# A change to a kernel

A Trainium2 kernel in raw Bass. Each change is traced through the code before it is run; then its result is given, and at the end why.

## The inputs

From the reference program:

~~~python
kernel_name = 'mk_prb_d1_jaxref_r8_2b400a'
_drawn_inputs = setup_inputs
def setup_inputs(seed: int=0):
    np.random.seed(seed)
    _w = jnp.asarray
    def _L0_attn_setup():
        import jax, jax.numpy as jnp
        import numpy as np
        B, S, D, H, F = (4, 1024, 128, 16, 64)
        DK = D // H
        EPS = 1e-06
        def _heads(x, W, b):
            y = jnp.einsum('bsd,de->bse', x, W) + b
            return y.reshape(x.shape[0], x.shape[1], H, DK).transpose(0, 2, 1, 3)
        key = jax.random.key(seed)
        ks = jax.random.split(key, 6)
        scale = 1.0 / np.sqrt(D)
        x = jax.random.normal(ks[0], (B, S, D), dtype=jnp.float32)
        Wq = jax.random.normal(ks[1], (D, D), dtype=jnp.float32) * scale
        Wk = jax.random.normal(ks[2], (D, D), dtype=jnp.float32) * scale
        Wv = jax.random.normal(ks[3], (D, D), dtype=jnp.float32) * scale
        Wo = jax.random.normal(ks[4], (D, D), dtype=jnp.float32) * scale
        rw = jax.random.normal(ks[5], (H, DK, F), dtype=jnp.float32) / np.sqrt(DK)
        zb = jnp.zeros((D,), dtype=jnp.float32)
        return {'x': x, 'Wq': Wq, 'bq': zb, 'Wk': Wk, 'bk': zb, 'Wv': Wv, 'bv': zb, 'Wo': Wo, 'bo': zb, 'rw': rw}
    _L0_attn_in = _L0_attn_setup()
    def _L0_ffn_setup():
        import jax, jax.numpy as jnp
        import numpy as np
        E, H, I = (8, 128, 512)
        B, S = (4, 256)
        key = jax.random.key(seed)
        k0, k1, k2, k3 = jax.random.split(key, 4)
        s = 0.02
        return {'hidden_states': jax.random.normal(k0, (B, S, H), dtype=jnp.float32), 'w1': jax.random.normal(k1, (E, H, I), dtype=jnp.float32) * s, 'b1': jnp.zeros((E, I), dtype=jnp.float32), 'w2': jax.random.normal(k2, (E, I, H), dtype=jnp.float32) * s, 'b2': jnp.zeros((E, H), dtype=jnp.float32), 'wr': jax.random.normal(k3, (H, E), dtype=jnp.float32) * s, 'br': jnp.zeros((E,), dtype=jnp.float32)}
    _L0_ffn_in = _L0_ffn_setup()
    _d = {'L0_attn_x': _L0_attn_in['x'], 'L0_attn_Wq': _L0_attn_in['Wq'], 'L0_attn_bq': _L0_attn_in['bq'], 'L0_attn_Wk': _L0_attn_in['Wk'], 'L0_attn_bk': _L0_attn_in['bk'], 'L0_attn_Wv': _L0_attn_in['Wv'], 'L0_attn_bv': _L0_attn_in['bv'], 'L0_attn_Wo': _L0_attn_in['Wo'], 'L0_attn_bo': _L0_attn_in['bo'], 'L0_attn_rw': _L0_attn_in['rw'], 'L0_ffn_w1': _L0_ffn_in['w1'], 'L0_ffn_b1': _L0_ffn_in['b1'], 'L0_ffn_w2': _L0_ffn_in['w2'], 'L0_ffn_b2': _L0_ffn_in['b2'], 'L0_ffn_wr': _L0_ffn_in['wr'], 'L0_ffn_br': _L0_ffn_in['br']}
    _x0 = _d['L0_attn_x']
    _d['L0_attn_x'] = jax.random.normal(jax.random.fold_in(jax.random.key(seed), 1), (16, 256, 128), dtype=_x0.dtype)
    del _x0
    return _d
def setup_inputs(seed=0):
    import zlib
    import numpy as np
    out = dict(_drawn_inputs(seed))
    spreads = {'L0_attn_bq': (0.0, 0.8),
     'L0_attn_bk': (0.0, 0.8),
     'L0_attn_bv': (0.0, 0.1),
     'L0_attn_bo': (0.0, 0.1),
     'L0_ffn_b1': (0.0, 0.636),
     'L0_ffn_b2': (0.0, 0.1),
     'L0_ffn_br': (0.0, 0.1)}
    factors = {}
    for name, (base, spread) in spreads.items():
        noise = np.random.default_rng([zlib.crc32(name.encode()), seed]).standard_normal(out[name].shape)
        drawn = base * np.exp(spread * noise) if base else spread * noise
        out[name] = jnp.asarray(drawn.astype(out[name].dtype))
    for name, factor in factors.items():
        out[name] = (out[name] * factor).astype(out[name].dtype)
    return out
~~~

## The kernel

This version passes the check below. Parts that the changes do not touch are left out, as marked.

~~~python
from contextlib import ExitStack
import concourse.bass as bass
from concourse import mybir
F32 = mybir.dt.float32
F32R = mybir.dt.float32r
BF16 = mybir.dt.bfloat16
I32 = mybir.dt.int32
ALU = mybir.AluOpType
ACT = mybir.ActivationFunctionType
AX = mybir.AxisListType
P = 128
D = 128
NBATCH, S = 16, 256
K = S // P
TILES = NBATCH * K
ROWS = NBATCH * S
H, DK, F = 16, 8, 64
G = 4
GH = H // G
GD = GH * DK
NC = H * F // P
HD = D // NC
E, I = 8, 512
IB = I // P
SLOTS = TILES + E - 1
XW = D + 2
CB = 2
CT = CB * K
CN = CB * S
CHUNKS = NBATCH // CB
VW = D + E
RT = 8
MERGED = 11
LATE = NBATCH - MERGED
AHEAD = 8
SLOT_RING = 10
Y_RING = 8
W1_RING = 4
X_RING = 4
H_RING = 4
HID = 3
REGS = 3
EARLY = 4
EARLY_X = {1: range(K * MERGED, K * MERGED + 3), 2: range(K * MERGED + 3, K * MERGED + 6), 3: range(K * MERGED + 6, TILES)}
NORM = [2] + [3] * (CHUNKS - 1)
COMP2 = D * E // P
BP = (2 * D + E) // E
CW = COMP2 + E
RW = 2 * XW
WX = I + IB
LN_EPS = 1e-5
EPS = 1e-6
def build(nc, x, Wq, bq, Wk, bk, Wv, bv, Wo, bo, rw, w1, b1, w2, b2, wr, br, out):
    ctx = ExitStack()
    with ctx:
        def sb(name, shape, dt):
            return ctx.enter_context(nc.sbuf_tensor(name, shape, dt))
        def sem(name):
            return ctx.enter_context(nc.semaphore(name))
        def strided(ap, dims):
            return bass.AP(ap.tensor, ap.offset, [list(ap.ap[0])] + [list(d) for d in dims])
        sorted_r = nc.dram_tensor("sorted_r", [SLOTS * P, RW], F32, kind="Internal").ap()
        w1x = nc.dram_tensor("w1x", [E * P, WX], F32, kind="Internal").ap()
        halves = sorted_r.rearrange("q (h w) -> (q h) w", h=2)
        ident = sb("ident", [P, P], F32)
        before = sb("before", [P, P], BF16)
# ... lines 67 to 80 left out
        ln_eps = sb("ln_eps", [P, 1], F32)
# ... lines 82 to 94 left out
        v_all = sb("v_all", [P, TILES, VW], F32)
# ... lines 96 to 110 left out
        warm = sb("warm", [P, 1], F32)
# ... lines 112 to 119 left out
        earlier = sb("earlier", [P, E, TILES], BF16)
# ... lines 121 to 124 left out
        first_slot = sb("first_slot", [P, E], F32)
        place_a = sb("place_a", [P, E, TILES], F32)
        place_b = sb("place_b", [P, E, TILES], F32)
        place_f = sb("place_f", [P, TILES], F32)
        place_i = sb("place_i", [P, TILES], I32)
        place_x = sb("place_x", [P, TILES], I32)
        place_r = sb("place_r", [P, TILES], I32)
        slot_no_i = sb("slot_no_i", [P, SLOTS], I32)
        slot_no = sb("slot_no", [P, SLOTS], F32)
        passed = sb("passed", [P, SLOTS, E], F32)
        expert_f = sb("expert_f", [P, SLOTS], F32)
        expert_no = sb("expert_no", [P, SLOTS], I32)
        gate_d = sb("gate_d", [P, TILES], F32)
        gate_e = sb("gate_e", [P, TILES], F32)
        gate_s = sb("gate_s", [P, TILES], F32)
        slot_rows = [sb(f"slot_rows{u}", [P, RW], F32) for u in range(SLOT_RING)]
        w1_slot = [sb(f"w1_slot{u}", [P, WX], F32) for u in range(W1_RING)]
        xsT = [sb(f"xsT{u}", [P, P], F32) for u in range(X_RING)]
        hidden_T = [q_all[:, u * I:(u + 1) * I] for u in range(H_RING)]
        y_sb = [k_all[:, u * D:(u + 1) * D] for u in range(Y_RING)]
        feat = [ctx.enter_context(nc.psum_tensor(f"feat{n}", [P, 1024], F32)) for n in range(2)]
        kv_ps_t = ctx.enter_context(nc.psum_tensor("kv_bank", [P, 512], F32))
        kt_ps_t = ctx.enter_context(nc.psum_tensor("kt_bank", [P, 512], F32))
        o_ps_t = ctx.enter_context(nc.psum_tensor("o_bank", [P, 512], F32))
        w_ps_t = ctx.enter_context(nc.psum_tensor("w_bank", [P, 512], F32))
        xnT_bank = [kv_ps_t[:, :], kt_ps_t[:, :]]
        q_bank = [feat[n][:, 0:CN] for n in range(2)]
        k_bank = [feat[n][:, CN:2 * CN] for n in range(2)]
        v_bank = [t[:, 0:K * VW].rearrange("p (k n) -> p k n", k=K) for t in (o_ps_t, w_ps_t)]
        rank_bank = w_ps_t[:, 0:E * TILES].rearrange("p (e t) -> p e t", e=E)
        count_bank = w_ps_t[:, E * TILES:E * TILES + E]
        kv_bank = kv_ps_t[:, 0:2 * (P + 1)].rearrange("p (a n) -> p a n", a=2)
        o_bank, kt_bank, wo_bank = o_ps_t[:, :], kt_ps_t[:, :], w_ps_t[:, 0:K * D]
        b1_bank = w_ps_t[:, 512 - E * IB:512]
        hid_bank = [feat[0][:, 0:I], feat[0][:, I:2 * I], feat[1][:, 0:I]]
        xsT_bank = [kv_ps_t[:, 0:P], feat[1][:, I:I + P]]
        y_bank = [o_ps_t[:, 0:D], kt_ps_t[:, 0:D]]
        zeroed = sem("zeroed")
        ones_made = sem("ones_made")
        eps_ready = sem("eps_ready")
        consts_ready = sem("consts_ready")
        rank_ready = sem("rank_ready")
        mask_ready = sem("mask_ready")
# ... lines 168 to 178 left out
        v_ps, v_saved = sem("v_ps"), sem("v_saved")
        v_spread = sem("v_spread")
        route, spread = sem("route"), sem("spread")
        counted, gate_in, gate_exp, placed = sem("counted"), sem("gate_in"), sem("gate_exp"), sem("placed")
        x_moved, r_moved = sem("x_moved"), sem("r_moved")
        kf_ps, qf_ps, kv_ps, turn_ps = sem("kf_ps"), sem("qf_ps"), sem("kv_ps"), sem("turn_ps")
        o_ps, pkT_ps, wo_ps = sem("o_ps"), sem("pkT_ps"), sem("wo_ps")
        k_act, k_dve, q_act, q_dve = sem("k_act"), sem("k_dve"), sem("q_act"), sem("q_dve")
        kv_ready, bias_ready, ka_ready, pk_ready = sem("kv_ready"), sem("bias_ready"), sem("ka_ready"), sem("pk_ready")
        inv_ready, tok_ready = sem("inv_ready"), sem("tok_ready")
        r_ready = sem("r_ready")
        slot_in = [sem(f"slot_in{u}") for u in range(SLOT_RING)]
        r_in = [sem(f"r_in{u}") for u in range(AHEAD)]
        w1_in = [sem(f"w1_in{u}") for u in range(W1_RING)]
        xsT_ps, xsT_ready = sem("xsT_ps"), sem("xsT_ready")
        hid_ps, hid_ready = sem("hid_ps"), sem("hid_ready")
        y_ps, y_gated, y_ready = sem("y_ps"), sem("y_gated"), sem("y_ready")
        y_out = [sem(f"y_out{u}") for u in range(Y_RING)]
        x_b = x.rearrange("b (p k) d -> b p (k d)", k=K)
        out_rows = out.rearrange("b s d -> (b s) d")
        def due(eng, s, n):
            if n > 0:
                eng.wait_ge(s, n)
        block = ctx.enter_context(nc.Block())
        @block.sync
        def _(sp):
            def load_x(c):
                sp.dma_start(x_all[:, CB * c:CB * (c + 1), :],
                             x_b[CB * c:CB * (c + 1)].rearrange("b p n -> p b n")).then_inc(x_in[c], 16)
            load_x(0)
# ... lines 209 to 226 left out
            sp.dma_start(sorted_r.rearrange("(j p) w -> p j w", p=P),
                         strided(ones_f[:, :], [(0, SLOTS), (1, RW)])).then_inc(filled, 16)
            sp.dma_start(w1x[:, 0:I], w1.rearrange("e p n -> (e p) n")).then_inc(w1x_in, 16)
            sp.dma_start(w2_sb[:, :].rearrange("p (e a d) -> p e a d", e=E, a=IB),
                         w2.rearrange("e (a p) d -> p e a d", p=P)).then_inc(w2_in, 16)
            sp.wait_ge(zeroed, 4)
# ... lines 233 to 237 left out
            sp.dma_start(w1x[:, I:WX].rearrange("(e p) a -> p e a", p=P),
                         b1_T[:, :].rearrange("p (e a) -> p e a", a=IB)).then_inc(w1x_in, 16)
            w1_reg = [sp.alloc_register(f"w1_of{n}") for n in range(2)]
            def load_w1(j):
                sp.reg_load(w1_reg[j % 2], expert_no[0:1, j:j + 1])
                e = sp.snap(w1_reg[j % 2], min_val=0, max_val=E - 1)
                due(sp, hid_ps, j - W1_RING + 1)
                due(sp, hid_ready, IB * (j - W1_RING + 1))
                sp.dma_start(w1_slot[j % W1_RING][:, :], w1x[bass.ds(e * P, P), :]).then_inc(w1_in[j % W1_RING], 16)
            def load_x_part(j):
                sp.dma_start(slot_rows[j][:, 0:XW], sorted_r[j * P:(j + 1) * P, 0:XW]).then_inc(slot_in[j], 16)
            def load_r_part(j):
                sp.dma_start(slot_rows[j][:, XW:RW], sorted_r[j * P:(j + 1) * P, XW:RW]).then_inc(r_in[j], 16)
            def load_slot(j):
                u = j % SLOT_RING
                due(sp, y_out[(j - SLOT_RING) % Y_RING], 16 * ((j - SLOT_RING) // Y_RING + 1))
                sp.dma_start(slot_rows[u][:, :], sorted_r[j * P:(j + 1) * P, :]).then_inc(slot_in[u], 16)
            sp.wait_ge(w1x_in, 32)
            sp.wait_ge(placed, 3)
            for j in range(W1_RING):
                load_w1(j)
            sp.wait_ge(x_moved, 16 * TILES)
            for j in range(AHEAD):
                load_x_part(j)
            sp.wait_ge(r_moved, 16 * LATE * K)
            for j in range(AHEAD):
                load_r_part(j)
                if j < 4:
                    load_w1(j + W1_RING)
            for j in range(AHEAD, SLOTS):
                load_w1(j)
                if j == AHEAD:
                    load_slot(j)
                    load_slot(j + 1)
                if j + 2 < SLOTS:
                    load_slot(j + 2)
        @block.gpsimd
        def _(pool):
            steps = [0]
            def then(ins):
                steps[0] += 1
                ins.then_inc(pool_step, 1)
                pool.wait_ge(pool_step, steps[0])
            pool.memset(ln_eps[:, :], LN_EPS).then_inc(eps_ready, 1)
            then(pool.memset(ident[:, :], 0.0))
            pool.affine_select(out=ident[:, :], in_=ident[:, :], compare_op=ALU.not_equal, fill=1.0, base=0,
                               pattern=[[-1, P]], channel_multiplier=1).then_inc(consts_ready, 1)
            pool.memset(ones_b[:, :], 1.0).then_inc(consts_ready, 1)
            def split_rows(c):
                then(pool.tensor_copy(comp_part[0][:, c], comp[:, c]))
                then(pool.tensor_tensor(comp[:, c], comp[:, c], comp_part[0][:, c], ALU.subtract))
                then(pool.tensor_copy(comp_part[1][:, c], comp[:, c]))
                then(pool.tensor_tensor(comp[:, c], comp[:, c], comp_part[1][:, c], ALU.subtract))
                return pool.tensor_copy(comp_part[2][:, c], comp[:, c])
            def normalise(c):
                pool.wait_ge(rstd_ready, c + 1)
                for t in range(c * CT, c * CT + NORM[c]):
                    ins = pool.tensor_scalar(rows_all[:, t, 0:D], x_all[:, t // K, (t % K) * D:(t % K + 1) * D],
                                             meanvar[:, t, 0:1], rstd[:, t:t + 1], ALU.subtract, ALU.mult)
                ins.then_inc(xn_ready, 1)
            pool.wait_ge(vr_in, 16 * 3)
            split_rows(slice(COMP2, CW)).then_inc(vr_parts, 1)
            normalise(0)
            then(pool.iota(rank_i[:, :, :], [[0, RT], [-1, E]], base=E, channel_multiplier=0))
# ... lines 302 to 304 left out
            pool.wait_ge(b_in, 16)
            split_rows(slice(0, COMP2)).then_inc(b_parts, 1)
            pool.memset(ones_f[:, :], 1.0).then_inc(ones_made, 1)
            for c in range(4, CHUNKS):
# ... lines 309 to 320 left out
            pool.tensor_copy(slot_no[:, :], slot_no_i[:, :]).then_inc(mask_ready, 1)
            pool.memset(rows_all[:, :, XW + D:RW], 0.0).then_inc(mask_ready, 1)
            pool.iota(rows_all[:, :, D + 1:XW].bitcast(I32), [[K * P, NBATCH], [1, K]], base=0, channel_multiplier=K) \
                .then_inc(mask_ready, 1)
            def out_bias(b):
                pool.wait_ge(kv_ready, 2 * (b + 1))
                due(pool, pk_ready, 2 * (b - 1))
                pool.tensor_scalar(o_bias[b % 2][:, :], kv_sum[b % 2][:, :], EPS, den_eps[:, 0:1], ALU.mult, ALU.add) \
                    .then_inc(bias_ready, 1)
            def spread_v(b):
                pool.wait_ge(v_saved, b + 1)
                due(pool, kv_ps, b - 1)
                pool.tensor_copy(v_ones[b % 2][:, :, :, 0:HD],
                                 v_all[:, K * b:K * (b + 1), 0:D].rearrange("p k (c d) -> p k c d", d=HD)).then_inc(v_spread, 1)
            def move_x(t):
                pool.indirect_dma_start(halves, bass.IndirectOffsetOnAxis(ap=place_x[:, t:t + 1], axis=0),
                                        rows_all[:, t, 0:XW], None).then_inc(x_moved, 16)
            def move_r(t):
                pool.indirect_dma_start(halves, bass.IndirectOffsetOnAxis(ap=place_r[:, t:t + 1], axis=0),
                                        rows_all[:, t, XW:RW], None).then_inc(r_moved, 16)
            def move_both(t):
                pool.indirect_dma_start(sorted_r, bass.IndirectOffsetOnAxis(ap=place_i[:, t:t + 1], axis=0),
                                        rows_all[:, t, :], None).then_inc(x_moved, 16)
            pool.wait_ge(bits_ready, 1)
            for b in range(2):
                spread_v(b)
            for b in range(NBATCH):
                out_bias(b)
                if b + 2 < NBATCH:
                    spread_v(b + 2)
                if b == 1:
                    pool.wait_ge(placed, 2)
                    pool.wait_ge(filled, 16)
                    pool.wait_ge(mask_ready, 10)
                if 1 <= b < 4:
                    for n, t in enumerate(EARLY_X[b]):
                        if n < 2:
                            pool.wait_ge((kf_ps, qf_ps)[n], b + 2)
                        move_x(t)
                if 4 <= b < 4 + MERGED:
                    pool.wait_ge(r_ready, b - 3)
                    for k in range(K):
                        pool.wait_ge((kf_ps, qf_ps)[k], b + 2)
                        move_both(K * (b - 4) + k)
            for b in range(MERGED, NBATCH):
                pool.wait_ge(r_ready, b + 1)
                for k in range(K):
                    move_r(K * b + k)
            def put(j):
                pool.wait_ge(y_ready, j + 1)
                pool.indirect_dma_start(out_rows, bass.IndirectOffsetOnAxis(ap=slot_rows[j % SLOT_RING][:, D + 1:XW].bitcast(I32), axis=0),
                                        y_sb[j % Y_RING], None, bounds_check=ROWS - 1, oob_is_err=False) \
                    .then_inc(y_out[j % Y_RING], 16)
            for j in range(SLOTS):
                put(j)
            for u in range(Y_RING):
                pool.wait_ge(y_out[u], 16 * ((SLOTS - 1 - u) // Y_RING + 1))
        @block.tensor
        def _(pe):
            def turn_rows(c):
                pe.wait_ge(xn_ready, c + 1)
                pe.wait_ge(xn_dve, c + 1)
                due(pe, xnT_ready, c - 1)
                for n in range(CT):
                    ins = pe.transpose(xnT_bank[c % 2][:, n * P:(n + 1) * P], rows_all[:, c * CT + n, 0:D], ident[:, :])
                ins.then_inc(xnT_ps, 1)
# ... lines 387 to 409 left out
            def k_features(b):
                s = b % 2
                due(pe, q_act, b)
                due(pe, q_dve, b)
                for k in range(K):
                    for g in range(G):
                        r = slice(GD * g, GD * (g + 1))
                        at = (g % 2) * 512 + k * GH * F
                        ins = pe.matmul(feat[g // 2][:, at:at + GH * F], k_all[r, b * S + k * P:b * S + (k + 1) * P],
                                        rw_bd[r, :], start=True, stop=True)
                ins.then_inc(kf_ps, 1)
            def q_features(b):
                pe.wait_ge(k_act, b + 1)
                pe.wait_ge(k_dve, b + 1)
                for half in range(2):
                    for g in range(G):
                        r = slice(GD * g, GD * (g + 1))
                        at = (g % 2) * 512 + half * S
                        ins = pe.matmul(feat[g // 2][:, at:at + S], rw_bd[r, half * P:(half + 1) * P],
                                        q_all[r, b * S:(b + 1) * S], start=True, stop=True)
                ins.then_inc(qf_ps, 1)
            def key_values(b):
                s = b % 2
                due(pe, kv_ready, 2 * b)
                pe.wait_ge(v_spread, b + 1)
                for par in range(2):
                    for k in range(K):
                        for j in range(G):
                            ins = pe.matmul(kv_bank[GD * j:GD * (j + 1), par, :], v_ones[s][:, k, 2 * j + par, :],
                                            k_feat[s][:, j * 2 * K + k * 2 + par, :], start=(k == 0), stop=(k == K - 1))
                ins.then_inc(kv_ps, 1)
            def turn(i):
                due(pe, ka_ready, i - 1)
                if i <= NBATCH:
                    pe.wait_ge(kv_ready, 2 * i)
                    for par in range(2):
                        ins = pe.transpose(kt_bank[:, par * P:(par + 1) * P], kv_T[(i - 1) % 2][:, par, :], ident[:, :])
                if i >= 3:
                    pe.wait_ge(tok_ready, i - 2)
                    for k in range(K):
                        ins = pe.transpose(kt_bank[:, S + k * P:S + (k + 1) * P], attn_tok[(i - 3) % 2][:, k, :], ident[:, :])
                ins.then_inc(turn_ps, 1)
            def outputs(b):
                s = b % 2
                pe.wait_ge(ka_ready, b + 1)
                pe.wait_ge(q_act, b + 1)
                pe.wait_ge(q_dve, b + 1)
                due(pe, tok_ready, b)
                for par in range(2):
                    for j in range(G):
                        ins = pe.matmul(o_bank[GD * j:GD * (j + 1), par * S:(par + 1) * S],
                                        ka[(b + 1) % 2][:, par * P + GD * j:par * P + GD * (j + 1)],
                                        q_feat[s][:, 2 * j + par, :], start=True, stop=True)
                ins.then_inc(o_ps, 1)
            def turn_outputs(b):
                pe.wait_ge(pk_ready, 2 * (b + 1))
                for k in range(K):
                    for par in range(2):
                        ins = pe.transpose(strided(o_bank[:, k * S + par * GD:k * S + par * GD + 1], [(2 * GD, G), (1, GD)]),
                                           pk[b % 2][:, par, k * P:(k + 1) * P], ident[:, :])
                ins.then_inc(pkT_ps, 1)
            def out_project(b):
                pe.wait_ge(ka_ready, b + 3)
                due(pe, r_ready, b)
                for k in range(K):
                    pe.matmul(wo_bank[:, k * D:(k + 1) * D], ones_b[:, :], bias_o, start=True, stop=False)
                    ins = pe.matmul(wo_bank[:, k * D:(k + 1) * D], ka[(b + 3) % 2][:, S + k * P:S + (k + 1) * P], wo_sb[:, :],
                                    start=False, stop=True)
                ins.then_inc(wo_ps, 1)
            pe.wait_ge(rw_in, 16 * H)
            pe.wait_ge(qk_saved, 2 * CHUNKS)
            for i in range(NBATCH):
                k_features(i)
                if i == 0:
# ... lines 484 to 490 left out
                    pe.wait_ge(b1_loaded, 16)
                    pe.transpose(b1_bank, b1_in[:, :], ident[0:E * IB, 0:E * IB]).then_inc(counted, 1)
                if i >= 2:
                    outputs(i - 2)
# ... lines 495 to 497 left out
                if i >= 4:
                    out_project(i - 4)
                q_features(i)
                if i >= 2:
                    turn_outputs(i - 2)
                if i >= 1:
                    turn(i)
                key_values(i)
            expert_reg = [pe.alloc_register(f"expert{n}") for n in range(REGS)]
            def read_expert(j):
                pe.reg_load(expert_reg[j % REGS], expert_no[0:1, j:j + 1])
            def expert_in(j):
                return pe.snap(expert_reg[j % REGS], min_val=0, max_val=E - 1)
            def turn_slot(j):
                pe.wait_ge(slot_in[j % SLOT_RING], 16 * (j // SLOT_RING + 1))
                due(pe, xsT_ready, j - 1)
                pe.transpose(xsT_bank[j % 2], slot_rows[j % SLOT_RING][:, 0:D], ident[:, :]).then_inc(xsT_ps, 1)
            def up(j):
                bank = hid_bank[j % HID]
                pe.wait_ge(w1_in[j % W1_RING], 16 * (j // W1_RING + 1))
                pe.wait_ge(xsT_ready, j + 1)
                due(pe, hid_ready, IB * (j - HID + 1))
                for a in range(IB):
                    ins = pe.matmul(bank[:, a * P:(a + 1) * P], w1_slot[j % W1_RING][:, a * P:(a + 1) * P], xsT[j % X_RING][:, :],
                                    start=True, stop=True)
                ins.then_inc(hid_ps, 1)
            def down(j):
                u, bank = j % H_RING, y_bank[j % 2]
                e = expert_in(j)
                pe.wait_ge(hid_ready, IB * (j + 1))
                if j - 2 < EARLY:
                    due(pe, y_gated, j - 1)
                else:
                    pe.wait_ge(y_ready, j - 1)
                pe.matmul(bank, ones_b[:, :], b2_rows[:, bass.ds(e * D, D)], start=True, stop=False)
                for a in range(IB):
                    ins = pe.matmul(bank, hidden_T[u][:, a * P:(a + 1) * P], w2_sb[:, bass.ds(e * IB * D + a * D, D)],
                                    start=False, stop=(a == IB - 1))
                ins.then_inc(y_ps, 1)
            pe.wait_ge(placed, 3)
            pe.wait_ge(b2_in, 16 * 3)
            pe.wait_ge(w2_in, 16)
            outputs(14)
            pe.wait_ge(kv_ready, 2 * NBATCH)
            turn_slot(0)
            out_project(12)
            pe.wait_ge(q_act, NBATCH)
            pe.wait_ge(q_dve, NBATCH)
            turn_slot(1)
            up(0)
            turn_outputs(14)
            turn(16)
            outputs(15)
            up(1)
            out_project(13)
            turn_slot(2)
            turn_outputs(15)
            turn(17)
            out_project(14)
            up(2)
            turn_slot(3)
            read_expert(0)
            turn(18)
            down(0)
            read_expert(1)
            turn_slot(4)
            out_project(15)
            pe.wait_ge(ka_ready, 18)
            for j in range(3, SLOTS):
                up(j)
                read_expert(j - 1)
                if j + 2 < SLOTS:
                    turn_slot(j + 2)
                down(j - 2)
            read_expert(SLOTS - 1)
            down(SLOTS - 2)
            down(SLOTS - 1)
        @block.scalar
        def _(act):
            act.wait_ge(eps_ready, 1)
            act.activation(warm[:, :], ln_eps[:, :], ACT.Sqrt)
            act.wait_ge(zeroed, 2)
            vr = comp[:, COMP2:CW]
# ... lines 581 to 583 left out
            def deviation(c):
                act.wait_ge(mv_ready, c + 1)
                t = slice(c * CT, (c + 1) * CT)
                act.activation(std[:, t], meanvar[:, t, 1], ACT.Sqrt, bias=ln_eps[:, 0:1]).then_inc(std_ready, 1)
            def save_xnT(c):
                act.wait_ge(xnT_ps, c + 1)
                due(act, v_ps, 2 * c - 2)
                act.activation(xnT[c % 2][:, :], xnT_bank[c % 2], ACT.Copy).then_inc(xnT_ready, 1)
            def save_qk(c, n):
                bank, bias, dst = ((q_bank, bq_col, q_all), (k_bank, bk_col, k_all))[n]
                act.wait_ge(qk_ps, 2 * c + n + 1)
                act.activation(dst[:, c * CN:(c + 1) * CN], bank[c % 2], ACT.Identity, bias=bias[:, 0:1]).then_inc(qk_saved, 1)
            def save_v(c, h):
                act.wait_ge(v_ps, 2 * c + h + 1)
                at = K * (CB * c + h)
                act.activation(v_all[:, at:at + K, :], v_bank[h], ACT.Copy) \
                    .then_inc(v_saved, 1)
# ... lines 601 to 617 left out
            def k_relu(b):
                s = b % 2
                act.wait_ge(kf_ps, b + 1)
                due(act, kv_ps, b - 1)
                act.activation(k_feat[s][:, 0:2 * GH, 0:P], feat[0][:, :].rearrange("p (c n) -> p c n", n=P), ACT.Relu) \
                    .then_inc(k_act, 1)
            def q_relu(b):
                s = b % 2
                act.wait_ge(qf_ps, b + 1)
                due(act, o_ps, b - 1)
                act.activation(q_feat[s][:, 0:NC // 2, :].rearrange("p c n -> p (c n)"), feat[0][:, :], ACT.Relu) \
                    .then_inc(q_act, 1)
            def save_outputs(b):
                s = b % 2
                act.wait_ge(o_ps, b + 1)
                act.wait_ge(bias_ready, b + 1)
                due(act, pkT_ps, b - 1)
                for par in range(2):
                    act.activation(pk[s][:, par, :], o_bank[:, par * S:(par + 1) * S], ACT.Identity,
                                   bias=o_bias[s][:, par:par + 1]).then_inc(pk_ready, 1)
            def save_turned(i):
                lo = 0 if i <= NBATCH else S
                hi = 2 * S if i >= 3 else S
                act.wait_ge(turn_ps, i)
                due(act, o_ps, i - 2)
                due(act, wo_ps, i - 4)
                act.activation(ka[i % 2][:, lo:hi], kt_bank[:, lo:hi], ACT.Copy).then_inc(ka_ready, 1)
            act.wait_ge(mask_ready, 10)
            for i in range(NBATCH):
                k_relu(i)
                if i == 0:
# ... lines 649 to 653 left out
                if i >= 1:
                    save_turned(i)
            def gelu(j):
                act.wait_ge(hid_ps, j + 1)
                due(act, y_ps, j - H_RING + 1)
                for a in range(IB):
                    act.activation(hidden_T[j % H_RING][:, a * P:(a + 1) * P], hid_bank[j % HID][:, a * P:(a + 1) * P], ACT.Gelu,
                                   bias=w1_slot[j % W1_RING][:, I + a:I + a + 1]).then_inc(hid_ready, 1)
            save_outputs(14)
            gelu(0)
            save_turned(16)
            save_outputs(15)
            gelu(1)
            save_turned(17)
            gelu(2)
            save_turned(18)
            for j in range(3, SLOTS):
                gelu(j)
        @block.vector
        def _(dve):
            dve.memset(rw_bd[:, :], 0.0).then_inc(zeroed, 1)
            dve.memset(comp[:, COMP2:CW], 0.0).then_inc(zeroed, 1)
            dve.memset(bias_vro[:, :].bitcast(F32), 0.0).then_inc(zeroed, 1)
            def row_stats(c):
                dve.wait_ge(x_in[c], 16)
                for t in range(c * CT, (c + 1) * CT):
                    ins = dve.bn_stats(stats[:, t, :], x_all[:, t // K, (t % K) * D:(t % K + 1) * D])
                ins.then_inc(stats_ready, 1)
                dve.wait_ge(stats_ready, c + 1)
                for t in range(c * CT, (c + 1) * CT):
                    ins = dve.bn_aggr(meanvar[:, t, :], stats[:, t, :])
                ins.then_inc(mv_ready, 1)
            def row_scale(c):
                dve.wait_ge(std_ready, c + 1)
                t = slice(c * CT, (c + 1) * CT)
                dve.reciprocal(rstd[:, t], std[:, t]).then_inc(rstd_ready, 1)
            steps = [0]
            def then(ins):
                steps[0] += 1
                ins.then_inc(route, 1)
                dve.wait_ge(route, steps[0])
# ... lines 695 to 708 left out
            def normalise(c):
                dve.wait_ge(rstd_ready, c + 1)
                for t in range(c * CT + NORM[c], (c + 1) * CT):
                    ins = dve.tensor_scalar(rows_all[:, t, 0:D], x_all[:, t // K, (t % K) * D:(t % K + 1) * D],
                                            meanvar[:, t, 0:1], rstd[:, t:t + 1], ALU.subtract, ALU.mult)
                ins.then_inc(xn_dve, 1)
# ... lines 715 to 736 left out
            then(dve.tensor_scalar(head_mask[:, 0:F], head_mask[:, F:P], -1.0, 1.0, ALU.mult, ALU.add))
            dve.tensor_scalar(den_eps[:, :], bit_f[:, 1:2], EPS, None, ALU.mult).then_inc(bits_ready, 1)
            def count_slots():
                dve.wait_ge(counted, 2)
                dve.tensor_copy(b1_T[:, :], b1_bank).then_inc(b1_ready, 1)
                then(dve.tensor_scalar(cnt_i[:, :], count_bank, float(P - 1), None, ALU.add))
                then(dve.tensor_scalar(tiles_i[:, :], cnt_i[:, :], 7, None, ALU.arith_shift_right))
                then(dve.tensor_copy(tiles_f[:, :], tiles_i[:, :]))
                then(dve.tensor_tensor_scan(tiles_upto[:, :], ones_f[:, 0:E], tiles_f[:, :], 0.0, ALU.mult, ALU.add))
                then(dve.tensor_tensor(first_slot[:, :], tiles_upto[:, :], tiles_f[:, :], ALU.subtract))
                then(dve.tensor_scalar(first_slot[:, :], first_slot[:, :], float(P), None, ALU.mult))
            def place_rows():
                then(dve.tensor_tensor(place_a[:, :, :], rank_bank, strided(first_slot[:, 0:1], [(1, E), (0, TILES)]),
                                       ALU.add))
                then(dve.tensor_tensor(place_b[:, :, :], place_a[:, :, :], onehot[:, :, :], ALU.mult))
                then(dve.tensor_reduce(place_f[:, :], place_b[:, :, :].rearrange("p e t -> p t e"), AX.X, ALU.add))
                then(dve.tensor_copy(place_i[:, :], place_f[:, :]))
                then(dve.tensor_tensor(place_x[:, :], place_i[:, :], place_i[:, :], ALU.add))
                dve.tensor_scalar(place_r[:, :], place_x[:, :], 1, None, ALU.add).then_inc(placed, 1)
                dve.wait_ge(gate_exp, 1)
                then(dve.tensor_scalar(gate_s[:, :], gate_e[:, :], 1.0, None, ALU.add))
                dve.reciprocal(rows_all[:, :, D], gate_s[:, :]).then_inc(placed, 1)
            def name_experts():
                then(dve.tensor_tensor(passed[:, :, :], strided(slot_no[:, 0:1], [(1, SLOTS), (0, E)]),
                                       strided(tiles_upto[:, 0:1], [(0, SLOTS), (1, E)]), ALU.is_ge))
                then(dve.tensor_reduce(expert_f[:, :], passed[:, :, :], AX.X, ALU.add))
                dve.tensor_scalar(expert_no[:, :], expert_f[:, :], float(E - 1), None, ALU.min).then_inc(placed, 1)
            def k_relu(b):
                s = b % 2
                dve.wait_ge(kf_ps, b + 1)
                due(dve, kv_ps, b - 1)
                dve.tensor_scalar(k_feat[s][:, 2 * GH:4 * GH, 0:P], feat[1][:, :].rearrange("p (c n) -> p c n", n=P),
                                  0.0, None, ALU.max).then_inc(k_dve, 1)
            def q_relu(b):
                s = b % 2
                dve.wait_ge(qf_ps, b + 1)
                due(dve, o_ps, b - 1)
                dve.tensor_scalar(q_feat[s][:, NC // 2:NC, :].rearrange("p c n -> p (c n)"), feat[1][:, :],
                                  0.0, None, ALU.max).then_inc(q_dve, 1)
            def residual(b):
                dve.wait_ge(wo_ps, b + 1)
                dve.tensor_tensor(rows_all[:, K * b:K * (b + 1), XW:XW + D], wo_bank.rearrange("p (k d) -> p k d", k=K),
                                  x_all[:, b, :].rearrange("p (k d) -> p k d", k=K), ALU.add).then_inc(r_ready, 1)
            def token_rows(b):
                s = b % 2
                dve.wait_ge(pkT_ps, b + 1)
                dve.reciprocal(inv_den[:, :].rearrange("p (c h) -> p c h", h=2),
                               strided(o_bank[:, HD:HD + 1], [(2 * HD, K * NC), (DK, 2)])).then_inc(inv_ready, 1)
                dve.wait_ge(inv_ready, b + 1)
                due(dve, turn_ps, b + 1)
                dve.tensor_tensor(strided(attn_tok[s][:, 0, 0:1], [(HD, K * NC), (DK, 2), (1, DK)]),
                                  strided(o_bank[:, 0:1], [(2 * HD, K * NC), (DK, 2), (1, DK)]),
                                  strided(inv_den[:, 0:1], [(2, K * NC), (1, 2), (0, DK)]), ALU.mult).then_inc(tok_ready, 1)
            def mask_kv(b):
                s = b % 2
                dve.wait_ge(kv_ps, b + 1)
                due(dve, turn_ps, b - 1)
                due(dve, bias_ready, b - 1)
                for par in range(2):
                    dve.scalar_tensor_tensor(out=kv_T[s][:, par, :], in0=kv_bank[:, par, 0:P],
                                             scalar=kv_bank[:, par, P:P + 1], in1=head_mask[:, :],
                                             op0=ALU.add, op1=ALU.mult,
                                             accum_out=kv_sum[s][:, par:par + 1]).then_inc(kv_ready, 1)
            dve.wait_ge(mask_ready, 10)
            for i in range(NBATCH):
                k_relu(i)
                if i >= 4:
                    residual(i - 4)
                q_relu(i)
                if i >= 2:
                    token_rows(i - 2)
                mask_kv(i)
                if i == 0:
# ... lines 810 to 812 left out
                if i == 2:
                    name_experts()
            def save_xsT(j):
                dve.wait_ge(xsT_ps, j + 1)
                due(dve, hid_ps, j - X_RING + 1)
                dve.tensor_copy(xsT[j % X_RING][:, :], xsT_bank[j % 2]).then_inc(xsT_ready, 1)
            def gate_y(j):
                dve.wait_ge(y_ps, j + 1)
                dve.tensor_scalar(y_sb[j % Y_RING], y_bank[j % 2], slot_rows[j % SLOT_RING][:, D:D + 1], None,
                                  ALU.mult).then_inc(y_gated, 1)
            def add_res(j):
                dve.wait_ge(y_gated, j + 1)
                dve.wait_ge(r_in[j], 16)
                dve.tensor_tensor(y_sb[j % Y_RING], y_sb[j % Y_RING], slot_rows[j % SLOT_RING][:, XW:XW + D], ALU.add) \
                    .then_inc(y_ready, 1)
            def finish_y(j):
                dve.wait_ge(y_ps, j + 1)
                if j < AHEAD:
                    dve.wait_ge(r_in[j], 16)
                due(dve, y_out[j % Y_RING], 16 * (j // Y_RING))
                dve.scalar_tensor_tensor(out=y_sb[j % Y_RING], in0=y_bank[j % 2],
                                         scalar=slot_rows[j % SLOT_RING][:, D:D + 1], in1=slot_rows[j % SLOT_RING][:, XW:XW + D],
                                         op0=ALU.mult, op1=ALU.add).then_inc(y_ready, 1)
            save_xsT(0)
            residual(12)
            save_xsT(1)
            token_rows(14)
            residual(13)
            save_xsT(2)
            token_rows(15)
            residual(14)
            save_xsT(3)
            gate_y(0)
            save_xsT(4)
            residual(15)
            for j in range(3, SLOTS):
                if j + 2 < SLOTS:
                    save_xsT(j + 2)
                if j - 2 < EARLY:
                    gate_y(j - 2)
                else:
                    finish_y(j - 2)
                if j == EARLY + 1:
                    for n in range(EARLY):
                        add_res(n)
            finish_y(SLOTS - 2)
            finish_y(SLOTS - 1)
_NAMES = ["x", "Wq", "bq", "Wk", "bk", "Wv", "bv", "Wo", "bo", "rw", "w1", "b1", "w2", "b2", "wr", "br"]
def kernel(L0_attn_x, L0_attn_Wq, L0_attn_bq, L0_attn_Wk, L0_attn_bk, L0_attn_Wv, L0_attn_bv, L0_attn_Wo, L0_attn_bo,
# ... lines 862 to 869 left out
    for name, a in zip(_NAMES, given):
        a = np.ascontiguousarray(a)
        arrays[f"in_{name}"] = a
        args.append(nc.dram_tensor(f"in_{name}", a.shape, mybir.dt.from_np(a.dtype), kind="ExternalInput").ap())
    out = nc.dram_tensor("out", [NBATCH, S, D], F32, kind="ExternalOutput").ap()
# ... lines 875 to 878 left out
~~~

## The check

Each version is built for the chip and then run in the instruction-level simulator with its race detector on. The run must end, and the outputs must be finite and agree with the reference within bounds. A version can fail by a data race, a semaphore race, a deadlock, NaN or inf, wrong values, a read of memory that it has not written, or a refusal by the build. The simulator fills memory that was never written with NaN and refuses most reads of bytes that still belong to an earlier tile.

## Change 1, to the kernel above

~~~diff
--- before.py
+++ after.py
@@ -30,18 +30,19 @@
 CHUNKS = NBATCH // CB
 VW = D + E
 RT = 8
-MERGED = 11
+MERGED = 10
 LATE = NBATCH - MERGED
-AHEAD = 8
-SLOT_RING = 10
-Y_RING = 8
+AHEAD = 10
+FIRST = 2
+SLOT_RING = 12
+Y_RING = 12
 W1_RING = 4
 X_RING = 4
 H_RING = 4
 HID = 3
 REGS = 3
-EARLY = 4
-EARLY_X = {1: range(K * MERGED, K * MERGED + 3), 2: range(K * MERGED + 3, K * MERGED + 6), 3: range(K * MERGED + 6, TILES)}
+EARLY = AHEAD
+EARLY_X = {2: 3, 3: 3, 4: 1, 5: 1, 6: 1, 7: 1, 8: 1, 9: 1}
 NORM = [2] + [3] * (CHUNKS - 1)
 COMP2 = D * E // P
 BP = (2 * D + E) // E
@@ -137,7 +138,8 @@
         gate_d = sb("gate_d", [P, TILES], F32)
         gate_e = sb("gate_e", [P, TILES], F32)
         gate_s = sb("gate_s", [P, TILES], F32)
-        slot_rows = [sb(f"slot_rows{u}", [P, RW], F32) for u in range(SLOT_RING)]
+        slots_all = sb("slots_all", [P, SLOT_RING, RW], F32)
+        slot_rows = [slots_all[:, u, :] for u in range(SLOT_RING)]
         w1_slot = [sb(f"w1_slot{u}", [P, WX], F32) for u in range(W1_RING)]
         xsT = [sb(f"xsT{u}", [P, P], F32) for u in range(X_RING)]
         hidden_T = [q_all[:, u * I:(u + 1) * I] for u in range(H_RING)]
@@ -157,8 +159,8 @@
         o_bank, kt_bank, wo_bank = o_ps_t[:, :], kt_ps_t[:, :], w_ps_t[:, 0:K * D]
         b1_bank = w_ps_t[:, 512 - E * IB:512]
         hid_bank = [feat[0][:, 0:I], feat[0][:, I:2 * I], feat[1][:, 0:I]]
-        xsT_bank = [kv_ps_t[:, 0:P], feat[1][:, I:I + P]]
-        y_bank = [o_ps_t[:, 0:D], kt_ps_t[:, 0:D]]
+        xsT_bank = [feat[1][:, I:I + P], kv_ps_t[:, 0:P]]
+        y_bank = [feat[1][:, I + P:I + P + D], kv_ps_t[:, P:P + D]]
         zeroed = sem("zeroed")
         ones_made = sem("ones_made")
         eps_ready = sem("eps_ready")
@@ -188,7 +190,8 @@
         inv_ready, tok_ready = sem("inv_ready"), sem("tok_ready")
         r_ready = sem("r_ready")
         slot_in = [sem(f"slot_in{u}") for u in range(SLOT_RING)]
-        r_in = [sem(f"r_in{u}") for u in range(AHEAD)]
+        x_part_in = [sem(f"x_part_in{n}") for n in range(2)]
+        r_in = sem("r_in")
         w1_in = [sem(f"w1_in{u}") for u in range(W1_RING)]
         xsT_ps, xsT_ready = sem("xsT_ps"), sem("xsT_ready")
         hid_ps, hid_ready = sem("hid_ps"), sem("hid_ready")
@@ -199,6 +202,12 @@
         def due(eng, s, n):
             if n > 0:
                 eng.wait_ge(s, n)
+        def rows_in(eng, j):
+            if j < AHEAD:
+                eng.wait_ge(x_part_in[0 if j < FIRST else 1], 16)
+            else:
+                u = j % SLOT_RING
+                eng.wait_ge(slot_in[u], 16 * (j // SLOT_RING + (0 if u < AHEAD else 1)))
         block = ctx.enter_context(nc.Block())
         @block.sync
         def _(sp):
@@ -244,10 +253,13 @@
                 due(sp, hid_ps, j - W1_RING + 1)
                 due(sp, hid_ready, IB * (j - W1_RING + 1))
                 sp.dma_start(w1_slot[j % W1_RING][:, :], w1x[bass.ds(e * P, P), :]).then_inc(w1_in[j % W1_RING], 16)
-            def load_x_part(j):
-                sp.dma_start(slot_rows[j][:, 0:XW], sorted_r[j * P:(j + 1) * P, 0:XW]).then_inc(slot_in[j], 16)
-            def load_r_part(j):
-                sp.dma_start(slot_rows[j][:, XW:RW], sorted_r[j * P:(j + 1) * P, XW:RW]).then_inc(r_in[j], 16)
+            def load_x_part(n):
+                js = slice(0, FIRST) if n == 0 else slice(FIRST, AHEAD)
+                sp.dma_start(slots_all[:, js, 0:XW],
+                             sorted_r[js.start * P:js.stop * P, 0:XW].rearrange("(j p) w -> p j w", p=P)).then_inc(x_part_in[n], 16)
+            def load_r_part():
+                sp.dma_start(slots_all[:, 0:AHEAD, XW:RW],
+                             sorted_r[0:AHEAD * P, XW:RW].rearrange("(j p) w -> p j w", p=P)).then_inc(r_in, 16)
             def load_slot(j):
                 u = j % SLOT_RING
                 due(sp, y_out[(j - SLOT_RING) % Y_RING], 16 * ((j - SLOT_RING) // Y_RING + 1))
@@ -257,18 +269,17 @@
             for j in range(W1_RING):
                 load_w1(j)
             sp.wait_ge(x_moved, 16 * TILES)
-            for j in range(AHEAD):
-                load_x_part(j)
+            for n in range(2):
+                load_x_part(n)
+            for j in range(W1_RING, AHEAD):
+                load_w1(j)
             sp.wait_ge(r_moved, 16 * LATE * K)
-            for j in range(AHEAD):
-                load_r_part(j)
-                if j < 4:
-                    load_w1(j + W1_RING)
+            load_r_part()
             for j in range(AHEAD, SLOTS):
-                load_w1(j)
                 if j == AHEAD:
                     load_slot(j)
                     load_slot(j + 1)
+                load_w1(j)
                 if j + 2 < SLOTS:
                     load_slot(j + 2)
         @block.gpsimd
@@ -344,25 +355,32 @@
             pool.wait_ge(bits_ready, 1)
             for b in range(2):
                 spread_v(b)
+            moved = [0]
             for b in range(NBATCH):
                 out_bias(b)
                 if b + 2 < NBATCH:
                     spread_v(b + 2)
-                if b == 1:
+                if b == 2:
                     pool.wait_ge(placed, 2)
                     pool.wait_ge(filled, 16)
                     pool.wait_ge(mask_ready, 10)
-                if 1 <= b < 4:
-                    for n, t in enumerate(EARLY_X[b]):
-                        if n < 2:
-                            pool.wait_ge((kf_ps, qf_ps)[n], b + 2)
-                        move_x(t)
+                pace = [(kf_ps, b + 2), (qf_ps, b + 2), (kv_ps, b + 2)]
                 if 4 <= b < 4 + MERGED:
                     pool.wait_ge(r_ready, b - 3)
                     for k in range(K):
-                        pool.wait_ge((kf_ps, qf_ps)[k], b + 2)
+                        pool.wait_ge(*pace[k])
                         move_both(K * (b - 4) + k)
-            for b in range(MERGED, NBATCH):
+                for n in range(EARLY_X.get(b, 0)):
+                    pool.wait_ge(*pace[n if b < 4 else K])
+                    move_x(K * MERGED + moved[0])
+                    moved[0] += 1
+                if 4 + MERGED <= b:
+                    pool.wait_ge(r_ready, b - 3)
+                    for k in range(K):
+                        if b + 1 < NBATCH:
+                            pool.wait_ge(*pace[k])
+                        move_r(K * (b - 4) + k)
+            for b in range(NBATCH - 4, NBATCH):
                 pool.wait_ge(r_ready, b + 1)
                 for k in range(K):
                     move_r(K * b + k)
@@ -509,7 +527,7 @@
             def expert_in(j):
                 return pe.snap(expert_reg[j % REGS], min_val=0, max_val=E - 1)
             def turn_slot(j):
-                pe.wait_ge(slot_in[j % SLOT_RING], 16 * (j // SLOT_RING + 1))
+                rows_in(pe, j)
                 due(pe, xsT_ready, j - 1)
                 pe.transpose(xsT_bank[j % 2], slot_rows[j % SLOT_RING][:, 0:D], ident[:, :]).then_inc(xsT_ps, 1)
             def up(j):
@@ -537,33 +555,40 @@
             pe.wait_ge(placed, 3)
             pe.wait_ge(b2_in, 16 * 3)
             pe.wait_ge(w2_in, 16)
+            pe.wait_ge(q_act, NBATCH)
+            pe.wait_ge(q_dve, NBATCH)
+            turn_slot(0)
             outputs(14)
             pe.wait_ge(kv_ready, 2 * NBATCH)
-            turn_slot(0)
+            turn_slot(1)
+            turn(16)
+            up(0)
             out_project(12)
-            pe.wait_ge(q_act, NBATCH)
-            pe.wait_ge(q_dve, NBATCH)
-            turn_slot(1)
-            up(0)
             turn_outputs(14)
-            turn(16)
+            up(1)
+            turn_slot(2)
+            out_project(13)
             outputs(15)
-            up(1)
-            out_project(13)
-            turn_slot(2)
-            turn_outputs(15)
-            turn(17)
-            out_project(14)
             up(2)
             turn_slot(3)
             read_expert(0)
+            down(0)
+            turn(17)
+            turn_outputs(15)
+            up(3)
+            turn_slot(4)
+            read_expert(1)
+            down(1)
+            out_project(14)
+            turn_slot(5)
             turn(18)
-            down(0)
-            read_expert(1)
-            turn_slot(4)
+            up(4)
+            turn_slot(6)
+            read_expert(2)
+            down(2)
             out_project(15)
-            pe.wait_ge(ka_ready, 18)
-            for j in range(3, SLOTS):
+            read_expert(3)
+            for j in range(5, SLOTS):
                 up(j)
                 read_expert(j - 1)
                 if j + 2 < SLOTS:
@@ -659,15 +684,17 @@
                 for a in range(IB):
                     act.activation(hidden_T[j % H_RING][:, a * P:(a + 1) * P], hid_bank[j % HID][:, a * P:(a + 1) * P], ACT.Gelu,
                                    bias=w1_slot[j % W1_RING][:, I + a:I + a + 1]).then_inc(hid_ready, 1)
+            act.activation(warm[:, :], ln_eps[:, :], ACT.Gelu)
             save_outputs(14)
+            save_turned(16)
             gelu(0)
-            save_turned(16)
+            gelu(1)
             save_outputs(15)
-            gelu(1)
+            gelu(2)
             save_turned(17)
-            gelu(2)
+            gelu(3)
             save_turned(18)
-            for j in range(3, SLOTS):
+            for j in range(4, SLOTS):
                 gelu(j)
         @block.vector
         def _(dve):
@@ -822,30 +849,32 @@
                                   ALU.mult).then_inc(y_gated, 1)
             def add_res(j):
                 dve.wait_ge(y_gated, j + 1)
-                dve.wait_ge(r_in[j], 16)
+                dve.wait_ge(r_in, 16)
                 dve.tensor_tensor(y_sb[j % Y_RING], y_sb[j % Y_RING], slot_rows[j % SLOT_RING][:, XW:XW + D], ALU.add) \
                     .then_inc(y_ready, 1)
             def finish_y(j):
                 dve.wait_ge(y_ps, j + 1)
-                if j < AHEAD:
-                    dve.wait_ge(r_in[j], 16)
                 due(dve, y_out[j % Y_RING], 16 * (j // Y_RING))
                 dve.scalar_tensor_tensor(out=y_sb[j % Y_RING], in0=y_bank[j % 2],
                                          scalar=slot_rows[j % SLOT_RING][:, D:D + 1], in1=slot_rows[j % SLOT_RING][:, XW:XW + D],
                                          op0=ALU.mult, op1=ALU.add).then_inc(y_ready, 1)
             save_xsT(0)
+            save_xsT(1)
             residual(12)
-            save_xsT(1)
             token_rows(14)
+            save_xsT(2)
             residual(13)
-            save_xsT(2)
-            token_rows(15)
-            residual(14)
             save_xsT(3)
             gate_y(0)
+            token_rows(15)
             save_xsT(4)
+            gate_y(1)
+            residual(14)
+            save_xsT(5)
+            save_xsT(6)
+            gate_y(2)
             residual(15)
-            for j in range(3, SLOTS):
+            for j in range(5, SLOTS):
                 if j + 2 < SLOTS:
                     save_xsT(j + 2)
                 if j - 2 < EARLY:
~~~

### Trace

**Step 1. Hunks in order.**
- Constants: MERGED 10, so LATE is 6. AHEAD 10, FIRST 2, SLOT_RING 12, Y_RING 12, EARLY = AHEAD = 10. EARLY_X becomes counts per batch.
- `slots_all` [P, 12, 260] replaces ten separate `slot_rows` buffers.
- `xsT_bank` swaps order. `y_bank` moves from `o_ps_t`/`kt_ps_t` into the second bank of `feat[1]` and into `kv_ps_t`.
- Semaphores: `x_part_in[2]` is new, `r_in` becomes a single semaphore, and `rows_in` picks the wait.
- SP: two x loads, one r load, and a new order of `load_w1` and `load_slot`.
- Pool: new pacing of `move_x`, `move_both` and `move_r`.
- PE: `turn_slot` uses `rows_in`. The tail before the loop is reordered and the loop starts at 5.
- ACT: a Gelu warm-up, a new tail order, and a loop from 4.
- DVE: `add_res` waits on the one `r_in`, `finish_y` loses its `r_in` wait, the tail is reordered, and the loop starts at 5. The lines after `if j - 2 < EARLY:` are unchanged.

**Step 2. Are the scatter counts complete?** `move_both` runs for b = 4..13, tiles 0..19, so 20 increments of `x_moved`. EARLY_X sums to 3+3+1·6 = 12, tiles 20..31. The total of 32 meets `16 * TILES`. `move_r` runs for b = 14 and 15 (batches 10 and 11), then 12..15, giving 12 tiles, and SP waits for `16 * LATE * K` = 16·12. At b = 13, `pace` asks `kf_ps` and `qf_ps` for 15, and at b = 14 for 16; both are reached. At b = 15 the paced waits are skipped, and `r_ready` 12 comes from `residual(11)` in DVE trip 15. These counts agree.

**Step 3. Do the part loads match their waits?** `load_x_part(0)` covers slots 0..1 and part 1 covers 2..9, shapes [128, 2, 130] and [128, 8, 130] on both sides. `rows_in` asks 16 of the matching semaphore. The first ring loads are j = 10 and 11 into u = 10 and 11: `16*(0+1)`. For j = 12, u = 0, so `16*(1+0)` = 16, and that is the first increment of `slot_in[0]`. For j = 22, u = 10 gives 32, its second. The wait values match one load each. `slots_all` grows the slots by 2·260·4 = 2080 bytes per partition, which is small.

**Step 4. Do the y ring and its storage fit?** `y_sb` takes 12·128 = 1536 columns of `k_all`, whose width is 4096 by the code's batch indexing. PE waits for `q_act` and `q_dve` at NBATCH before the tail, so every key feature read is done. `load_slot(j)` waits on `y_out[(j-12)%12]`: for j = 10 the value is 16·(−1+1) = 0, skipped by `due`. For j = 12 it is `y_out[0]` at 16.

**Step 5. Can `y_out[0]` reach 16 in time?** Its first increment is `put(0)`, which begins with `pool.wait_ge(y_ready, j + 1)`, so it needs `y_ready` 1. For the first ten slots DVE uses `gate_y`, which does `.then_inc(y_gated, 1)` and leaves `y_ready` alone. `y_ready` 1 therefore comes from `add_res(0)`. That sits under the unchanged `if j == EARLY + 1:`, so it now runs at DVE trip j = 11, after that trip's `save_xsT(13)` and `gate_y(9)`.

**Step 6. What must DVE finish before trip 11?** Its loop starts at 5 with `save_xsT(7)`. Trip 8 does `save_xsT(10)` and trip 9 does `save_xsT(11)`; both are served by `load_slot(10)` and `load_slot(11)`, which need no `y_out`. Trip 10 begins with `save_xsT(12)`, which waits for `xsT_ps` 13, the transpose of slot 12.
PE issues `turn_slot(12)` in its trip j = 10; `rows_in(pe, 12)` waits for `slot_in[0]` ≥ 16.
SP first increments `slot_in[0]` by `load_slot(12)`, issued in its j = 10 trip after `load_w1(10)`, and it first waits for `y_out[0]` ≥ 16.

**Step 7. Does any path break that circle?** `load_slot(12)` needs `put(0)`; `put(0)` needs `add_res(0)`; `add_res(0)` follows `save_xsT(12)` in DVE order; `save_xsT(12)` needs `turn_slot(12)`; and that needs `load_slot(12)`. `finish_y` also increments `y_ready`, but first at j = 10, which DVE reaches in trip 12. No other printed line increments `y_ready` or `y_out[0]`. Before the change, EARLY was 4, so `add_res` ran in trip 5 while the first reused slot, 10, was turned in trip 8. The circle is therefore new, and no timing avoids it.

**Step 8. Do the shared banks stay apart?** `xsT_bank[0]` is `feat[1]` columns 512..639 and `y_bank[0]` is columns 640..767: one 2 KiB bank. `xsT_bank[1]` and `y_bank[1]` share `kv_ps_t`. In the PE tail `turn_slot(6)` is followed by `down(2)`, both even. `save_xsT(6)` on DVE starts once `xsT_ps` is 7, while `down(2)` waits only for `hid_ready` and `y_gated` 1. So a PE write and a DVE read of one bank, in different columns, can overlap. The Trainium skill's PSUM page says two engines on one bank and quadrant collide even at disjoint columns. In the loop, `turn_slot(j + 2)` and `down(j - 2)` repeat the pairing. This is a possible second fault. Whether it is met depends on timing, or on the checker ordering by bank and not by bytes.

**Step 9. Do accumulation groups suffer?** Each `down` issues its five matmuls consecutively on PE, without a transpose between them, so the shared bank's bits cleared by a transpose do not break a partial sum. That question closes by the order in `down`.

**Step 10. Remaining places.** For j < 10, the `r_in` wait sits in `add_res`; `finish_y` first serves j = 10, whose whole row arrives with `slot_in[10]`, so the removed wait is not missed. `down(11)` asks `y_gated` 10 and `down(12)` asks `y_ready` 11; the counts are right if reached. The ACT warm-up reads the written `ln_eps`.

**Step 11. Weighing.** The slot 12 circle among SP, Pool, DVE and PE holds on every schedule and stops the run about a quarter of the way into the expert slots. The shared bank overlap comes earlier in time but hangs on timing and on granularity. The forecast is a hang, with a bank race as the runner-up.

Verdict before the run: it deadlocks (chance of passing: 3 in 100).

### Result

The version failed with a data race.

~~~text
PsumBankConflict: PSUM bank conflict (core 0): DVE READ(feat1) and the earlier PE WRITE(feat1) both use PSUM bank 3, partitions 0-31, and nothing orders them: the earlier instruction is PE instruction #964 and engine DVE is only synchronized with PE instructions through #953.
Prior Instruction I-2478 :  PE Matmult wait:S[xsT_ready]>=3 out=[dt.float32@feat1_set+512:[[1024, 128], [1, 128]]] in=[dt.float32@ident_set:[[128, 128], [1, 128]], dt.float32@slots_all_set+1040:[[3120, 128], [1, 128]]] start_tensor_calc=True stop_tensor_calc=True is_transpose=True tile_size=(128, 128) tile_position=(0, 0)  update:S[xsT_ps]++1
Current Instruction I-5545 : DVE TensorScalarPtr wait:S[y_ps]>=1 out=[dt.float32@k_all_set:[[4096, 128], [1, 128]]] in=[dt.float32@feat1_set+640:[[1024, 128], [1, 128]], dt.float32@slots_all_set+128:[[3120, 128], [1, 1]]] op0=AluOpType.mult reverse0=False op1=AluOpType.bypass reverse1=False apply_transpose=False is_tensor_scalar_addr=False is_scalar_tensor_tensor=False is_tensor_tensor_scan=False negate_second_output=False  update:S[y_gated]++1
~~~

## Trying a fix

Step 8's shared bank, met from the other side: PE #964 is `turn_slot(4)` (slot 4·260 = 1040) writing `feat1` bank 3 while `gate_y(0)` reads column 640. Separate `xsT` and `y` banks need one-behind waits. Step 7's circle still needs `add_res` earlier.

~~~diff
--- before.py
+++ after.py
@@ -42,5 +42,5 @@
 HID = 3
 REGS = 3
-EARLY = AHEAD
+EARLY = AHEAD - 2
 EARLY_X = {2: 3, 3: 3, 4: 1, 5: 1, 6: 1, 7: 1, 8: 1, 9: 1}
 NORM = [2] + [3] * (CHUNKS - 1)
@@ -160,6 +160,6 @@
         b1_bank = w_ps_t[:, 512 - E * IB:512]
         hid_bank = [feat[0][:, 0:I], feat[0][:, I:2 * I], feat[1][:, 0:I]]
-        xsT_bank = [feat[1][:, I:I + P], kv_ps_t[:, 0:P]]
-        y_bank = [feat[1][:, I + P:I + P + D], kv_ps_t[:, P:P + D]]
+        xsT_bank = [feat[1][:, I:I + P], feat[1][:, I + P:I + 2 * P]]
+        y_bank = [kv_ps_t[:, 0:D], kv_ps_t[:, D:2 * D]]
         zeroed = sem("zeroed")
         ones_made = sem("ones_made")
@@ -529,5 +529,5 @@
             def turn_slot(j):
                 rows_in(pe, j)
-                due(pe, xsT_ready, j - 1)
+                due(pe, xsT_ready, j)
                 pe.transpose(xsT_bank[j % 2], slot_rows[j % SLOT_RING][:, 0:D], ident[:, :]).then_inc(xsT_ps, 1)
             def up(j):
@@ -544,8 +544,8 @@
                 e = expert_in(j)
                 pe.wait_ge(hid_ready, IB * (j + 1))
-                if j - 2 < EARLY:
-                    due(pe, y_gated, j - 1)
+                if j - 1 < EARLY:
+                    due(pe, y_gated, j)
                 else:
-                    pe.wait_ge(y_ready, j - 1)
+                    pe.wait_ge(y_ready, j)
                 pe.matmul(bank, ones_b[:, :], b2_rows[:, bass.ds(e * D, D)], start=True, stop=False)
                 for a in range(IB):
~~~

Each shared bank now has one kind of use, and PE writes it only after DVE's previous read. With `EARLY` 8, `add_res(0)` runs in trip 9, before `save_xsT(12)`, and its `r_in` wait covers `finish_y(8)` and `finish_y(9)`. The stricter waits could close a new circle, but the tail's PE, ACT and DVE orders satisfy each one. A fault hidden later in the expert loop is the remaining risk. Chance of passing: 85 in 100.

The patched version passed the check.

The run confirms the patched version in the simulator, not on a chip. The patch cures the fault: each wait orders a PE write after DVE's previous read of that bank. It gives up the overlap of a turn or `down` with that read, and the early half for slots 8 and 9. Waits across the old pairs were another place. The hang was never run, so the `EARLY` line is not proven alone.

## Why change 1 failed

The rule goes by bank and 32-partition quadrant, not by byte; the message names bank 3 and partitions 0-31, and the Trainium skill's PSUM page supports it. Before the change the two `xsT` and two `y` tiles lay in four banks, so a wait two slots back covered each bank's last read. A run on a chip could go wrong too: that page reports collisions and wrong reads at disjoint columns when the accesses overlap.

The trace in hindsight. Step 8 found the shared bank but took a later pair and too weak a verdict. It examined `turn_slot(6)` followed by `down(2)` and left the fault dependent on "timing, or on the checker ordering by bank and not by bytes". That pair is unordered too, but a pair met earlier is `gate_y(0)` against `turn_slot(4)`. Listing each wait from `down(0)` to `turn_slot(4)` against DVE's order `save_xsT(3)`, `gate_y(0)` would have shown it.

The check needs only the missing order and goes by bank and quadrant, so steps 8 and 11 were false where they let the overlap depend on timing. Step 11 was also false where it forecast that the hang, which lies later in the run, would be what ends it.

The circle of steps 5 to 7 holds up on recount, but no run reached it: the conflict stops the simulator earlier. The patched version breaks it by placing `add_res` in trip 9, before the turn of the first reused slot is awaited.

To carry over. When a change moves two PSUM tiles into one bank on the same 32-partition quadrant, check every access to either tile by TensorE, VectorE or ScalarE against every access to the other by a different one of these engines, for a wait or a chain of waits that orders them, because disjoint columns do not separate them. An unordered pair met early outranks a certain hang met later.
